# A change to a kernel

A Trainium2 kernel in raw Bass. Each change is traced through the code before it is run; then its result is given, and at the end why.

## The inputs

From the reference program:

~~~python
kernel_name = 'mk_gnn_resnorm_d4_gnn_r64_1de653'
~~~

The reference program's inputs, by name, type and shape:

~~~text
x: float32 [100000, 32]
src: int32 [25000]
dst: int32 [25000]
edge_attr_16: float32 [25000, 16]
edge_attr_32: float32 [25000, 32]
edge_weight: float32 [25000]
L0_gnn_W1: float32 [48, 64]
L0_gnn_b1: float32 [64]
L0_gnn_W2: float32 [64, 32]
L0_gnn_b2: float32 [32]
L1_gnn_w: float32 [4, 32, 32]
L1_gnn_fc_w: float32 [1, 64]
L1_gnn_fc_b: float32 [1]
L1_gnn_bias: float32 [32]
L2_gnn_weight: float32 [32, 32]
L3_gnn_eps: float32 [5]
L3_gnn_W1: float32 [5, 32, 32]
L3_gnn_b1: float32 [5, 32]
L3_gnn_W2: float32 [5, 32, 32]
L3_gnn_b2: float32 [5, 32]
~~~

## The kernel

This version passes the check below. Parts that the changes do not touch are left out, as marked.

~~~python
from contextlib import ExitStack
import concourse.bass as bass
from concourse import mybir
F32 = mybir.dt.float32
I32 = mybir.dt.int32
U8 = mybir.dt.uint8
I8 = mybir.dt.int8
BF16 = mybir.dt.bfloat16
ALU = mybir.AluOpType
ACT = mybir.ActivationFunctionType
AXX = mybir.AxisListType.X
P = 128
NODES, EDGES, F = 100000, 25000, 32
C = P // F
NT = -(-EDGES // (C * P))
J = NT * P
ROWS = C * J
KB = 7
NB = NT // KB
W = KB * P
SUB = 8
SW = J // SUB
HEADS = 4
PARTS = 3
HALF = 32768
SC = HALF // P
EP, ER = 125, 200
ATT = 16 + 32 + 1 + 1
ROW4 = 2 * F
NEG = -1.0e30
EPS = 1e-5
SPLIT, PAD, FAR = 51000.0, 110000.0, 30000.0
HID = 64
GINE = 1
NL = 3 + GINE
DJ = NODES // C
DW = 512
DR = DW // P
ND = -(-DJ // DW)
EARLY = 5
DL = 3
BG = 7
NW = 9 * C + 5
N_CONST = 12
assert SUB * HEADS == F and SW * SUB == J and NT % KB == 0 and ROWS % (P * BG) == 0
STEPS = {
    "turn_in": (1, 1, 0, 0, 0), "ln_rows": (2, 3, 1, 1, 0), "rows_out": (1, 1, 0, 0, 1), "ln": (2, 3, 1, 0, 0),
    "mlp": (2, 1, 1, 0, 0), "edge": (4, 4, 1, 0, 0), "score": (1, 1, 0, 0, 0), "attend": (8, 0, 5, 0, 0),
    "scale": (1, 1, 1, 0, 0), "to_row4": (2, 2, 1, 0, 0), "from_row4": (2, 4, 0, 0, 0), "final": (1, 3, 2, 0, 0),
}
D_PE, D_ACT, D_DVE, D_STEPS = 4, 12, 9, 10
def dense_order():
    order = []
    for k in range(D_STEPS * (-(-ND // DL)) + 6):
        for lane in range(DL):
            u, n = divmod(k - 3 * lane, D_STEPS)
            if u >= 0 and DL * u + lane < ND:
                order.append((DL * u + lane, n))
    return order
FILL = (0, 35, 7)
class Count:
    def __init__(self, pe=0, act=0, dve=0, load=0, store=0):
        self.pe, self.act, self.dve, self.load, self.store = pe, act, dve, load, store
def count_steps():
    before, now = {}, [(0,) * 5, (0,) * 5]
    def step(lane, kind, *key):
        assert key not in before
        before[key] = Count(*now[lane])
        now[lane] = tuple(a + b for a, b in zip(now[lane], STEPS[kind]))
    for b in range(NB):
        step(b % 2, "turn_in", "turn", 1, b)
    for L in range(3):
        if L == 1:
            step(0, "score", "score", 0)
        for b in range(SUB if L == 1 else NB):
            step(b % 2, ("edge", "attend", "scale")[L], "msg", L, b)
        before["sums", L] = Count(*now[1])
        for b in range(NB):
            step(b % 2, "rows_out", "table", L, b)
        if L == 0:
            for b in range(NB):
                step(b % 2, "turn_in", "turn", 0, b)
        before["back", L] = Count(*now[1])
        for b in range(NB):
            step(b % 2, "ln", "local", L, b)
        for b in range(NB):
            step(b % 2, "ln_rows", "other", L, b)
            if L == 2:
                step(b % 2, "to_row4", "to4", b)
                step(b % 2, "mlp", "last", 0, b)
                step(b % 2, "final", "final", 0, b)
    for b in range(NB):
        step(b % 2, "from_row4", "from4", b)
    before["sums", 3] = before["back", 3] = Count(*now[1])
    for b in range(NB):
        step(b % 2, "mlp", "last", 1, b)
        step(b % 2, "final", "final", 1, b)
    return before, now
def build(nc, x, src, dst, ea16, ea32, ew, w1a, b1a, w2a, b2a, watt, fcw, fcb, batt, wz, wzt, eps, wg, bg, out):
    ctx = ExitStack()
    with ctx:
        def sb(name, shape, dt=F32):
            return ctx.enter_context(nc.sbuf_tensor(name, shape, dt))
        def sem(name):
            return ctx.enter_context(nc.semaphore(name))
        def dram(name, shape, dt=F32):
            return nc.dram_tensor(name, shape, dt, kind="Internal").ap()
        attN = dram("attN", (EDGES, ATT))
        attS = dram("attS", (ROWS, ATT))
        row4 = dram("row4", (ROWS, ROW4))
        table = dram("table", (ROWS, F))
        upd = dram("upd", (ROWS, F))
        sorted_d = [dram(f"sorted{i}", (HALF + 2, 1)) for i in range(2)]
        list_d = dram("list", (HALF, 1))
        mask_d = [dram(f"mask{i}", (2, ROWS), U8) for i in range(2)]
        big = sb("big", [P, 4 * J])
        S, D, T1, T2 = (big[:, i * J:(i + 1) * J] for i in range(4))
        rest = sb("rest", [P, J])
        EA = rest[:, :]
        at = [0]
        def part(n):
            a = rest[:, at[0]:at[0] + n]
            at[0] += n
            assert at[0] <= J
            return a
        flips = part(16 * 2 * SC // 4).bitcast(I8).rearrange("p (k w) -> p k w", k=16)
        va, vb, t0, t1, t2, t3 = (part(2 * SC) for _ in range(6))
        srt = [part(SC), part(SC)]
        iop = part(SC)
        nat32, nat16, nat_w = big[0:EP, 0:6400], big[0:EP, 6400:9600], big[0:EP, 9600:9800]
        nat_dst, nat_src = (big[0:EP, a:a + 200].bitcast(I32) for a in (9800, 10000))
        index2, gray = (big[:, a:a + 2 * SC].bitcast(I32) for a in (10240, 10752))
        nat_att = big[0:EP, 2 * J:2 * J + ER * ATT]
        NS, NE, PF, QB = (sb(n, [P, J], U8) for n in ("not_start", "not_end", "first_seg", "last_seg"))
        RI = [sb(f"rows{i}", [P, W]) for i in range(2)]
        AB = [sb(f"arg{i}", [P, W]) for i in range(2)]
        HB = [sb(f"hid{i}", [P, W]) for i in range(2)]
        X3 = [sb(f"res{i}", [P, W]) for i in range(2)]
        RA = sb("edge_rows", [P, KB * C * ATT])
        mask8 = RA[:, 0:98].bitcast(U8).rearrange("p (m f) -> p m f", m=2)
        G = [RA[:, i * BG * F:(i + 1) * BG * F] for i in range(4)]
        ident = sb("ident", [P, P])
        center = sb("center", [P, P])
        mean = sb("mean", [P, P])
        shf = sb("shf", [P, P])
        shb = sb("shb", [P, P])
        ltri = part(P)
        wA = sb("wA", [P, 2, P])
        wE = sb("wE", [64, 2, P])
        wB = sb("wB", [P, 2, P])
        wH = sb("wH", [P, 4, P])
        wSc = rest[:, 0:2 * SUB * P].rearrange("p (s q m) -> p s q m", s=2, q=SUB)
        wSel = rest[0:PARTS * C * HEADS, 2 * SUB * P:2 * SUB * P + HEADS * P // 2].bitcast(BF16).rearrange("p (h m) -> p h m", h=HEADS)
        marks = rest[0:PARTS * C * HEADS, 3 * SUB * P:3 * SUB * P + C * HEADS]
        proj = sb("proj", [P, 2 * HEADS])
        e32, hm, hmt = sb("piece_marks", [P, F]), sb("head_marks", [P, HEADS]), sb("head_rows", [HEADS, P])
        ends, run = sb("ends", [P, 2 * F]), sb("running", [HEADS, 3 * F + 1])
        wZ = sb("wZ", [P, 2, P])
        wG = sb("wG", [P, 2 * GINE, P])
        wX = sb("wX", [P, GINE, P])
        cols = sb("cols", [P, 32])
        zero_c, eps_c, cb_c, fcb_c, b1a_c, b2a_c, batt_c = (cols[:, i:i + 1] for i in range(7))
        carry, ctmp, spare, eps2_c = (cols[:, i:i + 1] for i in range(7, 11))
        bg_c = cols[:, 11:11 + 2 * GINE]
        eps_g = cols[:, 21:21 + GINE]
        rs_c = cols[:, 26:28]
        cy_c = cols[:, 28:30]
        rm_c = cols[:, 30:32]
        fcr = sb("fcr", [P, 2 * F])
        cb_row = sb("cb_row", [P, F])
        wat = sb("wat", [P, 4 * F])
        wtmp = part(4 * F)
        packed = X3[0][:, 0:SW].bitcast(U8).rearrange("p (m w) -> p m w", m=4)
        ns8, ne8, pf8, qb8 = (packed[:, m, :] for m in range(4))
        sc_, mx_, tm_, sm_ = (T1[:, m * SW:(m + 1) * SW] for m in range(4))
        cut = T1[:, SW:SW + PARTS * SW // 2].bitcast(BF16).rearrange("p (a w) -> p a w", a=PARTS)
        parts = T1[0:PARTS * C * HEADS, 4 * SW:4 * SW + SUB * SW // 2].bitcast(BF16).rearrange("p (k w) -> p k w", k=SUB)
        rowb = X3[0][0:1, 0:2 * P + 1]
        sG, dG, jI = (sb(n, [P, C * NT], I32) for n in ("src_id", "dst_id", "src_row"))
        sU = sb("src_end", [P, C * NT], I32)
        dUI = sb("dst_end", [P, C * NT], I32)
        home, frm = sb("home", [P, C * NT], I32), sb("from", [P, C * NT], I32)
        pos1, eid = sb("position", [P, C * NT], I32), sb("edge_id", [P, C * NT], I32)
        eI = frm
        ps = [[ctx.enter_context(nc.psum_tensor(f"ps{l}{u}", [P, 1024], F32)) for u in range(2)] for l in range(2)]
        pi = ps[1][1]
        pc = ps[1][1][:, W:W + P]
        dR, dA, dH, dX = ([S[:, (4 * l + i) * DW:(4 * l + i + 1) * DW] for l in range(DL)] for i in range(4))
        dP = [[(ps[0][0], ps[0][1], ps[1][0])[l][:, u * DW:(u + 1) * DW] for u in range(2)] for l in range(DL)]
        inv = sb("inverse", [P, max(DL * 4 * DR, 2 * KB * C)])
        consts = sem("consts")
        w_zero = sem("weights_cleared")
        w_in = sem("weights_in")
        src_in = sem("src_in")
        nat_in = sem("natural_in")
        nat_rows = sem("natural_rows")
        attn_out = sem("attn_out")
        ready = sem("weights_ready")
        wz_mm = sem("wz_mm")
        turn_rdy, turned = sem("turn_ready"), sem("turned")
        small_rdy, small_mm = sem("small_ready"), sem("small_mm")
        dchain = sem("dve_chain")
        srt_rdy = sem("sorted_ready")
        srt_out = sem("sorted_out")
        nb_in = sem("neighbours_in")
        pieces_in = sem("pieces_in")
        mask_rdy, mask_out, mask_in = sem("mask_ready"), sem("mask_out"), sem("mask_in")
        idx_rdy = sem("index_ready")
        pool_ok = sem("pool_chain")
        ga = [sem("att_rows0"), sem("att_rows1")]
        dcol = sem("dst_col")
        atts_out = [sem("atts_out0"), sem("atts_out1")]
        gx = [sem("x_src_rows"), sem("x_dst_rows")]
        pe_n = [sem("pe_lane0"), sem("pe_lane1")]
        act_n = [sem("act_lane0"), sem("act_lane1")]
        dve_n = [sem("dve_lane0"), sem("dve_lane1")]
        ld_n = [sem("load_lane0"), sem("load_lane1")]
        st_n = [sem("store_lane0"), sem("store_lane1")]
        ra_in = sem("edge_rows_in")
        dpe, dact, ddve, dld, dst_ = ([sem(f"dense_{n}{l}") for l in range(DL)] for n in ("pe", "act", "dve", "load", "store"))
        e_rdy, e_exp = sem("exp_ready"), sem("exp_done")
        att_rdy, parts_in = sem("att_ready"), sem("att_parts_in")
        fix_n = sem("prefix_ready")
        tot_n = sem("total_ready")
        cr_rdy, cr_mm, cr_used = sem("carry_ready"), sem("carry_shifted"), sem("carry_used")
        gs = [sem(f"picked_in{i}") for i in range(C * NT // BG)]
        ss = [sem(f"put_out{i}") for i in range(C * NT // BG)]
        upd_n = sem("updates_out")
        zeroed = sem("zeroed")
        r4_out = [sem("row4_out0"), sem("row4_out1")]
        table_out = sem("table_out")
        g4 = [sem("row4_in0"), sem("row4_in1")]
        fin = sem("final_put")
        block = ctx.enter_context(nc.Block())
        def blk(t, b, w=W):
            return t[:, b * w:(b + 1) * w]
        def rows128(t, b):
            return t.rearrange("(b k p c) w -> b p k (c w)", b=NB, k=KB, p=P, c=C)[b]
        def xrows(t, i):
            j0 = min(i * DW, DJ - DW)
            return t.rearrange("(j c) f -> j (c f)", c=C)[j0:j0 + DW, :].rearrange("(p r) q -> p (r q)", r=DR)
        NA = KB * C * ATT
        att_buf = [T1[:, i * NA:(i + 1) * NA] for i in range(2)]
        N4 = KB * C * ROW4
        r4_buf = [T1[:, i * N4:(i + 1) * N4] for i in range(2)]
        g4_buf = [T2[:, i * N4:(i + 1) * N4] for i in range(2)]
        before, _ = count_steps()
        order = dense_order()
        def kview(t):
            return t.rearrange("p (k w) -> p k w", k=KB)
        def dense_blocks(l):
            return -(-(ND - l) // DL)
        def uses(b):
            return b // 2
        @block.sync
        def _(sp):
            sp.dma_start(nat_src, src.rearrange("(p r) -> p r", r=ER)).then_inc(src_in, 16)
            sp.dma_start(nat_dst, dst.rearrange("(p r) -> p r", r=ER)).then_inc(nat_in, 16)
            sp.dma_start(nat_w, ew.rearrange("(p r) -> p r", r=ER)).then_inc(nat_in, 16)
            sp.dma_start(nat16, ea16.rearrange("(p r) w -> p (r w)", r=ER)).then_inc(nat_in, 16)
            sp.dma_start(nat32, ea32.rearrange("(p r) w -> p (r w)", r=ER)).then_inc(nat_in, 16)
            sp.wait_ge(consts, N_CONST)
            sp.wait_ge(w_zero, 1)
            n = 0
            def win(o, i):
                nonlocal n
                sp.dma_start(o, i).then_inc(w_in, 16)
                n += 1
            def column(v):
                return v.rearrange("(f o) -> f o", o=1)
            with nc.allow_non_contiguous_dma(reason="small weights"):
                for c in range(C):
                    q = slice(F * c, F * c + F)
                    g, h = divmod(c, 2)
                    win(wA[q, g, HID * h:HID * h + HID], w1a[0:F, :])
                    win(wE[16 * c:16 * c + 16, g, HID * h:HID * h + HID], w1a[F:F + 16, :])
                    win(wB[HID * h:HID * h + HID, g, q], w2a)
                    win(wat[q, :], watt.rearrange("f h o -> f (h o)"))
                    win(wZ[q, 0, q], wzt)
                    win(wG[q, :, q], wg[:, 8:10, :])
                    win(bg_c[q, :], bg[:, 8:10])
                    win(b2a_c[q, :], column(b2a))
                    win(batt_c[q, :], column(batt))
                for h in range(2):
                    win(b1a_c[HID * h:HID * h + HID, :], column(b1a))
                win(fcr[:, :], fcw.to_broadcast([P, 2 * F]))
                win(fcb_c, fcb.rearrange("(o w) -> o w", o=1).to_broadcast([P, 1]))
                win(eps_g, eps.rearrange("(o w) -> o w", o=1)[:, 4:5].to_broadcast([P, GINE]))
            assert n == NW
            sp.wait_ge(nat_rows, 4)
            sp.dma_start(attN.rearrange("(p r) w -> p (r w)", r=ER), nat_att).then_inc(attn_out, 16)
            for b in range(NB):
                sp.dma_start(upd.rearrange("(b p r) w -> b p (r w)", b=NB, p=P)[b], RI[0][:, :]).then_inc(zeroed, 16)
            with nc.allow_non_contiguous_dma(reason="end marks"):
                for i in range(2):
                    sp.dma_start(sorted_d[i][0:1, :], zero_c[0:1, :]).then_inc(zeroed, 16)
                    sp.dma_start(sorted_d[i][HALF + 1:HALF + 2, :], zero_c[0:1, :]).then_inc(zeroed, 16)
            sp.wait_ge(zeroed, 16 * (NB + 4))
            def after_sort(i, k):
                sp.wait_ge(srt_rdy, k)
                sp.dma_start(sorted_d[i][1:HALF + 1, :].rearrange("(p f) o -> p (f o)", p=P), srt[i]).then_inc(srt_out, 16)
                sp.wait_ge(srt_out, 16 * k)
                base = sorted_d[i].rearrange("n o -> (n o)")
                for off, o in ((1, t0), (2, t1)):
                    sp.dma_start(o[0:98, 0:256].rearrange("q (g p) -> q g p", g=2),
                                 base[off:off + ROWS].rearrange("(g q p) -> q g p", g=2, q=98)).then_inc(nb_in, 16)
                for off, o in ((0, t2[:, 0:196]), (1, t2[:, 256:452]), (2, t3[:, 0:196])):
                    sp.dma_start(o, base[off:off + ROWS].rearrange("(p f) -> p f", p=P)).then_inc(nb_in, 16)
            def masks_out(i):
                sp.wait_ge(mask_rdy, i + 1)
                with nc.allow_non_contiguous_dma(reason="rows of 196 bytes"):
                    sp.dma_start(mask_d[i].rearrange("m (p f) -> p m f", p=P), mask8).then_inc(mask_out, 16)
                sp.wait_ge(mask_out, 16 * (i + 1))
            def masks_in(i):
                for m, o in ((0, NS), (1, NE)):
                    for c in range(C):
                        sp.dma_start(o[F * c:F * c + F, :],
                                     mask_d[i][m:m + 1, c * J:(c + 1) * J].to_broadcast([F, J])).then_inc(mask_in, 16)
            def after_list(i, k):
                sp.wait_ge(srt_rdy, k)
                sp.dma_start(list_d.rearrange("(p f) o -> p (f o)", p=P), t0[:, 0:256]).then_inc(srt_out, 16)
                sp.wait_ge(srt_out, 16 * k)
                sp.dma_start(t1[0:98, 0:256].rearrange("q (g p) -> q g p", g=2),
                             list_d.rearrange("n o -> (n o)")[0:ROWS].rearrange("(g q p) -> q g p", g=2, q=98)).then_inc(nb_in, 16)
            after_sort(0, 1)
            masks_out(0)
            masks_in(0)
            for b in range(NB):
                sp.wait_ge(ga[b % 2], 16 * C * KB * (uses(b) + 1))
                sp.dma_start(rows128(attS, b), kview(att_buf[b % 2])).then_inc(atts_out[b % 2], 16)
            after_sort(1, 2)
            masks_out(1)
            after_list(0, 3)
            for i in range(2):
                sp.wait_ge(atts_out[i], 16 * uses(NB + 1 - i))
            def lane_done(l, n):
                if n.pe:
                    sp.wait_ge(pe_n[l], n.pe)
                if n.act:
                    sp.wait_ge(act_n[l], n.act)
                if n.store:
                    sp.wait_ge(st_n[l], 16 * n.store)
            def load(l, n, ap):
                lane_done(l, n)
                sp.dma_start(kview(RI[l][:, :]) if len(ap.shape) == 3 else RI[l][:, :], ap).then_inc(ld_n[l], 16)
            def store(l, n, ap):
                sp.wait_ge(act_n[l], n.act + 1)
                sp.dma_start(ap, kview(RI[l][:, :]) if len(ap.shape) == 3 else RI[l][:, :]).then_inc(st_n[l], 16)
            def edge_rows(b, free):
                free(b)
                sp.dma_start(kview(RA[:, :]), rows128(attS, b)).then_inc(ra_in, 16)
            def read4(b):
                if b:
                    sp.wait_ge(dve_n[(b - 1) % 2], before["to4", b - 1].dve + 1)
                else:
                    sp.wait_ge(pe_n[1], before["other", 2, 1].pe)
            for L in range(3):
                def read_before(b):
                    if b:
                        sp.wait_ge(act_n[(b - 1) % 2], before["msg", L, b - 1].act + 1)
                if L in (0, 2):
                    for b in range(NB):
                        edge_rows(b, read_before)
                else:
                    sp.wait_ge(att_rdy, 1)
                    for a in range(PARTS):
                        for c in range(C):
                            row = (a * C + c) * HEADS
                            for k in range(SUB):
                                q = F * c + HEADS * k
                                sp.dma_start(parts[row:row + HEADS, k, :], cut[q:q + HEADS, a, :]).then_inc(parts_in, 16)
                for b in range(NB):
                    store(b % 2, before["table", L, b], rows128(table, b))
                for b in range(2):
                    sp.wait_ge(st_n[b], 16 * (before["table", L, NB - 2 + (NB - b) % 2].store + 1))
                sp.sem_inc(table_out, 1)
                if L == 0:
                    for m, o in ((0, ns8), (1, ne8)):
                        sp.dma_start(o, mask_d[0][m].rearrange("(k o w) -> k o w", o=1, w=SW).to_broadcast([F, HEADS, SW])).then_inc(pieces_in, 16)
                sp.wait_ge(upd_n, L + 1)
                for b in range(NB):
                    if L == 2:
                        edge_rows(b, read4)
                    if L < 2 or b < 2:
                        load(b % 2, before["other", L, b], rows128(upd, b))
                    if L == 2:
                        sp.wait_ge(act_n[b % 2], before["to4", b].act + 2)
                        sp.dma_start(rows128(row4, b), kview(r4_buf[b % 2])).then_inc(r4_out[b % 2], 16)
                        if b + 2 < NB:
                            sp.wait_ge(pe_n[b % 2], before["other", L, b].pe + 1)
                            sp.dma_start(kview(RI[b % 2][:, :]), rows128(upd, b + 2)).then_inc(ld_n[b % 2], 16)
            masks_in(1)
            sp.wait_ge(fin, 16 * 2 * C * NT)
        @block.gpsimd
        def _(pool):
            done = [0]
            def const(i):
                done[0] += 1
                i.then_inc(consts, 1)
                pool.wait_ge(consts, done[0])
            def bands(t, c, value):
                q = slice(F * c, F * c + F)
                const(nc.gpsimd.memset(t[q, q], value))
            for i, (t, value) in enumerate(((ident, 0.0), (ltri, 1.0), (mean, 0.0))):
                nc.gpsimd.memset(t[:, :], value).then_inc(pool_ok, 1)
                pool.wait_ge(pool_ok, i + 1)
            const(nc.gpsimd.affine_select(out=ident[:, :], in_=ident[:, :], compare_op=ALU.not_equal, fill=1.0,
                                          base=0, pattern=[[-1, P]], channel_multiplier=1))
            const(nc.gpsimd.affine_select(out=ltri[:, :], in_=ltri[:, :], compare_op=ALU.is_gt, fill=0.0,
                                          base=0, pattern=[[1, P]], channel_multiplier=-1))
            for c in range(C):
                bands(mean, c, 1.0 / F)
            const(nc.gpsimd.iota(index2[:, 0:SC], pattern=[[1, SC]], base=0, channel_multiplier=SC))
            const(nc.gpsimd.iota(index2[:, SC:2 * SC], pattern=[[1, SC]], base=HALF, channel_multiplier=SC))
            const(nc.gpsimd.iota(pos1[:, :], pattern=[[P, C * NT]], base=1, channel_multiplier=1))
            const(nc.gpsimd.iota(eid[:, :], pattern=[[1, C * NT]], base=0, channel_multiplier=ER))
            const(nc.gpsimd.iota(frm[:, 0:4], pattern=[[1, 4]], base=ER - 4, channel_multiplier=ER))
            const(nc.gpsimd.memset(cols[:, :], 0.0))
            assert done[0] == N_CONST
            def gather(o, t, index, m, signal):
                nc.gpsimd.indirect_dma_start(
                    out=o, out_offset=None, in_=t, in_offset=bass.IndirectOffsetOnAxis(ap=index[:, m:m + 1], axis=0),
                    bounds_check=t.shape[0] - 1, oob_is_err=False).then_inc(signal, 16)
            def scatter(t, index, m, i, signal):
                nc.gpsimd.indirect_dma_start(
                    out=t, out_offset=bass.IndirectOffsetOnAxis(ap=index[:, m:m + 1], axis=0), in_=i, in_offset=None,
                    bounds_check=t.shape[0] - 1, oob_is_err=False).then_inc(signal, 16)
            def tiles(b):
                return [(k * C + c, c * NT + b * KB + k) for k in range(KB) for c in range(C)]
            pool.wait_ge(attn_out, 16)
            pool.wait_ge(idx_rdy, 1)
            for b in range(NB):
                if b >= 2:
                    pool.wait_ge(atts_out[b % 2], 16 * uses(b))
                    pool.wait_ge(dcol, b - 1)
                for i, m in tiles(b):
                    gather(att_buf[b % 2][:, i * ATT:(i + 1) * ATT], attN, eI, m, ga[b % 2])
            pool.wait_ge(dcol, NB + 1)
            for b in range(NB):
                for i, m in tiles(b):
                    gather(D[:, b * W + i * F:b * W + (i + 1) * F], x, dG, m, gx[1])
            for b in range(NB):
                for i, m in tiles(b):
                    gather(T2[:, b * W + i * F:b * W + (i + 1) * F], x, sG, m, gx[0])
            first = []
            def updates(L):
                pool.wait_ge(table_out, L + 1)
                nb = C * NT // BG
                if L == 0:
                    pool.wait_ge(idx_rdy, 3)
                    for i in range(nb):
                        first.append(pool.value_load(home[0:1, i * BG:i * BG + 1], min_val=0, max_val=65535))
                for i in range(nb + 2):
                    if i < nb:
                        with pool.If(first[i] < ROWS):
                            if i >= 4:
# ... lines 457 to 470 left out
            def put(s, t, index, blocks):
                for b in blocks:
                    pool.wait_ge(dve_n[b % 2], before["final", s, b].dve + 2)
                    for i, m in tiles(b):
                        scatter(out, index, m, t[:, b * W + i * F:b * W + (i + 1) * F], fin)
# ... lines 476 to 489 left out
        def _(act):
            def one(i, l):
                i.then_inc(act_n[l], 1)
            def wait_pe(l, v):
                act.wait_ge(pe_n[l], v)
            def copy(l, o, i):
                one(nc.scalar.activation(o, i, ACT.Copy), l)
            def act_rows_in(l, n, o):
                wait_pe(l, n.pe + 1)
                copy(l, o, ps[l][0][:, 0:W])
            def act_rows_out(l, n, free=None):
                wait_pe(l, n.pe + 1)
                if n.store:
                    act.wait_ge(st_n[l], 16 * n.store)
                copy(l, RI[l][:, :], ps[l][1][:, 0:W])
            def act_ln(l, n, shift):
                wait_pe(l, n.pe + 1)
                one(nc.scalar.activation(HB[l][:, :], ps[l][0][:, 0:W], ACT.Square, bias=shift), l)
                wait_pe(l, n.pe + 2)
                one(nc.scalar.activation(HB[l][:, :], ps[l][1][:, 0:W], ACT.Ln, bias=eps_c), l)
                act.wait_ge(act_n[l], n.act + 2)
                one(nc.scalar.activation(HB[l][:, :], HB[l][:, :], ACT.Exp, scale=-0.5), l)
            def act_relu(l, v, o, u, bias):
                wait_pe(l, v)
                one(nc.scalar.activation(o, ps[l][u][:, 0:W], ACT.Relu, bias=bias), l)
# ... lines 515 to 525 left out
            def dense_store(i):
                l, u = i % DL, i // DL
                act.wait_ge(ddve[l], D_DVE * (u + 1))
                if i == ND - 1:
                    act.wait_ge(dst_[(i - 1) % DL], 16 * ((i - 1) // DL + 1))
                act.dma_start(xrows(out, i), dX[l]).then_inc(dst_[l], 16)
# ... lines 532 to 535 left out
                def go(o, i_, f, **k):
                    nc.scalar.activation(o, i_, f, **k).then_inc(dact[l], 1)
                def power(scale, add):
                    v = inv[:, l * 4 * DR:(l + 1) * 4 * DR]
                    go(v, v, ACT.Ln, bias=add, scale=scale)
                    act.wait_ge(dact[l], act0 + (2, 5, 11)[(1, 3, 8).index(n)])
                    go(v, v, ACT.Exp, scale=-0.5)
# ... lines 543 to 579 left out
            def turn_in(s, o):
                for b in range(NB):
                    act_rows_in(b % 2, before["turn", s, b], blk(o, b))
            def act_to4(b):
                l, n = b % 2, before["to4", b]
                o = r4_buf[l].rearrange("p (m w) -> p m w", w=ROW4)
                wait_pe(l, n.pe + 2)
                if b >= 2:
                    act.wait_ge(r4_out[l], 16 * uses(b))
                copy(l, o[:, :, F:2 * F], ps[l][1][:, 0:W].rearrange("p (m f) -> p m f", f=F))
                act.wait_ge(dve_n[l], n.dve + 1)
                one(nc.scalar.activation(o[:, :, 0:F], o[:, :, 0:F], ACT.Relu), l)
# ... lines 592 to 603 left out
            for L in range(3):
                if L == 1:
                    wait_pe(0, before["score", 0].pe + 1)
                    one(nc.scalar.activation(sc_, ps[0][0][:, 0:SW], ACT.Identity, bias=fcb_c), 0)
                    act.wait_ge(e_rdy, 1)
                    nc.scalar.activation(sc_, sc_, ACT.Exp).then_inc(e_exp, 1)
# ... lines 610 to 653 left out
        def _(pe):
            def mm(o, w, i, start=True, stop=True):
                for a, e in ((0, 512), (512, i.shape[-1])):
                    r = nc.tensor.matmul(o[:, a:e], w, i[:, a:e], start=start, stop=stop)
                return r
            def begin(l, n):
                if n.act:
                    pe.wait_ge(act_n[l], n.act)
                if n.dve:
                    pe.wait_ge(dve_n[l], n.dve)
            def turn_tiles(l, u, tile, rows=P):
                for k in range(KB):
                    r = nc.tensor.transpose(ps[l][u][0:rows, k * P:(k + 1) * P], tile(k), ident[:, :])
                r.then_inc(pe_n[l], 1)
            def pe_rows_out(l, n, t, w):
                begin(l, n)
                for k in range(KB):
                    r = nc.tensor.matmul(ps[l][1][:, k * P:(k + 1) * P], t[:, k * P:(k + 1) * P], w, start=True, stop=True)
                r.then_inc(pe_n[l], 1)
            def pe_ln_rows(l, n, t):
                begin(l, n)
                mm(ps[l][0], center[:, :], t, stop=False)
                pe.wait_ge(ld_n[l], 16 * (n.load + 1))
                for k in range(KB):
                    r = nc.tensor.matmul(ps[l][0][:, k * P:(k + 1) * P], RI[l][:, k * P:(k + 1) * P], ident[:, :],
                                         start=False, stop=k in (3, KB - 1))
                r.then_inc(pe_n[l], 1)
                pe.wait_ge(act_n[l], n.act + 1)
                mm(ps[l][1], mean[:, :], HB[l][:, :]).then_inc(pe_n[l], 1)
            def pe_ln(l, n, t, a=None, wa=None):
                begin(l, n)
                r = mm(ps[l][0], center[:, :], t, stop=a is None)
                if a is not None:
                    r = mm(ps[l][0], wa, a, start=False)
                r.then_inc(pe_n[l], 1)
                pe.wait_ge(act_n[l], n.act + 1)
                mm(ps[l][1], mean[:, :], HB[l][:, :]).then_inc(pe_n[l], 1)
            def pe_mlp(l, n, g, t, a=None):
                begin(l, n)
                r = mm(ps[l][0], wX[:, g, :], t, stop=a is None)
                if a is not None:
                    r = mm(ps[l][0], wG[:, 2 * g, :], a, start=False)
                r.then_inc(pe_n[l], 1)
                pe.wait_ge(act_n[l], n.act + 1)
                mm(ps[l][1], wG[:, 2 * g + 1, :], HB[l][:, :]).then_inc(pe_n[l], 1)
# ... lines 699 to 722 left out
            def dense_some(k):
                for i, n in order[at[0]:at[0] + k]:
                    dense(i, n)
                at[0] += k
            def pe_final(l, n, t, a):
                begin(l, n)
                for k in range(KB):
                    o = ps[l][0][:, k * P:(k + 1) * P]
                    nc.tensor.matmul(o, t[:, k * P:(k + 1) * P], center[:, :], start=True, stop=False)
                    r = nc.tensor.matmul(o, a[:, k * P:(k + 1) * P], center[:, :], start=False, stop=True)
                r.then_inc(pe_n[l], 1)
            turns = [0]
            def net_turn(t, w):
                turns[0] += 1
                pe.wait_ge(turn_rdy, turns[0])
                for a in range(0, w, P):
                    r = nc.tensor.transpose(pi[:, a:a + P], t[:, a:a + P], ident[:, :])
                r.then_inc(turned, 1)
                dense_some(FILL[0] if turns[0] <= 14 else FILL[2])
# ... lines 742 to 756 left out
            def small_wait():
                small[0] += 1
                pe.wait_ge(small_rdy, small[0])
            def index_tiles(arrays):
                small_wait()
                for o, t in enumerate(arrays):
                    for g in range(2):
                        r = nc.tensor.transpose(pi[:, 256 * o + 98 * g:256 * o + 98 * g + 98],
                                                t[0:98, g * P:(g + 1) * P], ident[0:98, 0:98])
                r.then_inc(small_mm, 1)
# ... lines 767 to 773 left out
                nc.tensor.matmul(pi[:, 2:3], shf[:, :], rs_c[:, 0:1], start=True, stop=True)
                for h in range(2):
                    r = nc.tensor.matmul(pi[0:1, 256 + h * P:256 + (h + 1) * P], rm_c[:, h:h + 1], ident[:, :], start=True, stop=True)
                r.then_inc(small_mm, 1)
                small_wait()
                for h in range(2):
                    r = nc.tensor.matmul(pi[:, 512 + h:513 + h], rowb[0:1, h * P:(h + 1) * P], ident[0:1, 0:1], start=True, stop=True)
                r.then_inc(small_mm, 1)
            pe.wait_ge(consts, N_CONST)
            net_sort(1, 15)
            index_tiles((t0, t1, t2))
            pe.wait_ge(idx_rdy, 1)
            pe.wait_ge(ready, 1)
            nc.tensor.matmul(pi[:, 0:P], wZ[:, 0, :], center[:, :], start=True, stop=True)
            nc.tensor.matmul(pi[:, 2 * P:2 * P + F], wtmp[:, :], center[:, 0:F], start=True, stop=True)
            nc.tensor.matmul(pi[:, P:P + 1], center[:, :], batt_c, start=True, stop=True).then_inc(wz_mm, 1)
            pe.wait_ge(ready, 2)
            for b in range(NB):
                dense_some(FILL[1])
            net_sort(1, 15)
            index_tiles((t0, t1, t2))
            net_join()
            net_sort(2, 16)
            index_tiles((t0, t2))
            dense_some(len(order))
            pe.wait_ge(idx_rdy, 3)
            pe.wait_ge(ready, 3)
            for l in range(DL):
                pe.wait_ge(dact[l], D_ACT * dense_blocks(l))
                pe.wait_ge(ddve[l], D_DVE * dense_blocks(l))
            def turn_in(s, rows):
                pe.wait_ge(gx[s], 16 * C * NT)
                for b in range(NB):
                    begin(b % 2, before["turn", s, b])
                    turn_tiles(b % 2, 0, lambda k: rows[:, b * W + k * P:b * W + (k + 1) * P])
            turn_in(1, D)
            shifts = [0]
            def carries(w):
                for i in range(C - 1):
                    if shifts[0]:
                        pe.wait_ge(cr_used, shifts[0])
                    shifts[0] += 1
                    pe.wait_ge(cr_rdy, shifts[0])
                    nc.tensor.matmul(pc[:, 0:1], w[:, :], ctmp, start=True, stop=True).then_inc(cr_mm, 1)
                pe.wait_ge(cr_used, shifts[0])
            def carries_packed(back):
                for turn in range(2):
                    if shifts[0]:
                        pe.wait_ge(cr_used, shifts[0])
                    shifts[0] += 1
                    pe.wait_ge(cr_rdy, shifts[0])
                    if turn == 0:
                        r = nc.tensor.matmul(pc[0:HEADS, 0:2 * F], hm[:, :], ends[:, :], start=True, stop=True)
                    else:
                        r = nc.tensor.matmul(pc[:, 2 * F:3 * F], hmt[:, :], run[:, 2 * F + back:3 * F + back], start=True, stop=True)
                    r.then_inc(cr_mm, 1)
                pe.wait_ge(cr_used, shifts[0])
            for L in range(3):
                fb, bb = (T2, T1) if L == 1 else (T1, T2)
                if L == 1:
                    pe.wait_ge(ready, 4)
                    begin(0, before["score", 0])
                    begin(1, before["msg", 1, 1])
                    for q in range(SUB):
                        for side, t in enumerate((S, D)):
                            r = mm(ps[0][0], wSc[:, side, q, :], blk(t, q, SW), start=q + side == 0, stop=q + side == SUB)
                    r.then_inc(pe_n[0], 1)
                    for back in range(4):
                        carries_packed(back % 2)
                for b in range(SUB if L == 1 else NB):
                    l, n = b % 2, before["msg", L, b]
                    if L == 0:
                        begin(l, n)
                        pe.wait_ge(act_n[l], n.act + 1)
                        turn_tiles(l, 0, lambda k: HB[l][:, k * 64:(k + 1) * 64], 64)
                        for g in range(2):
                            o = ps[l][1 - g]
                            pe.wait_ge(act_n[l], n.act + 2)
                            mm(o, wA[:, g, :], blk(D, b), stop=False)
                            mm(o, wE[:, g, :], AB[l][0:64, :], start=False).then_inc(pe_n[l], 1)
                        pe.wait_ge(act_n[l], n.act + 4)
                        mm(ps[l][1], wB[:, 0, :], HB[l][:, :], stop=False)
                        mm(ps[l][1], wB[:, 1, :], X3[l][:, :], start=False).then_inc(pe_n[l], 1)
                    elif L == 1:
                        begin(l, n)
                        pe.wait_ge(parts_in, 16 * PARTS * C * SUB)
                        for h in range(4):
                            if h:
                                pe.wait_ge(dve_n[l], n.dve + h)
                            mm(ps[l][0], wSel[:, h, :], parts[:, b, :]).then_inc(pe_n[l], 1)
                            pe.wait_ge(dve_n[l], n.dve + h + 1)
                            mm(ps[l][1], wH[:, h, :], HB[l][:, 0:SW], start=(h == 0), stop=(h == 3)).then_inc(pe_n[l], 1)
                    elif L == 2:
                        begin(l, n)
                        pe.wait_ge(act_n[l], n.act + 1)
                        turn_tiles(l, 0, lambda k: HB[l][:, k * P:(k + 1) * P])
                wa = wZ[:, 1, :] if L == 2 else center[:, :]
                begin(1, before["sums", L])
                carries(shf)
                for b in range(NB):
                    pe.wait_ge(fix_n, L * NB + b + 1)
                    pe_rows_out(b % 2, before["table", L, b], blk(fb, b), wa)
                if L == 0:
                    turn_in(0, T2)
                begin(1, before["back", L])
                carries(shb)
                for b in range(NB):
                    pe.wait_ge(tot_n, L * NB + b + 1)
                    pe_ln(b % 2, before["local", L, b], blk(S, b), blk(bb, b), wa)
                for b in range(NB):
                    pe_ln_rows(b % 2, before["other", L, b], blk(D, b))
                    if L == 2:
                        l = b % 2
                        begin(l, before["to4", b])
                        for u, t in enumerate((S, D)):
                            turn_tiles(l, u, lambda k: t[:, b * W + k * P:b * W + (k + 1) * P])
                        pe_mlp(l, before["last", 0, b], 0, blk(S, b))
                        pe_final(l, before["final", 0, b], blk(S, b), AB[l])
            for b in range(NB):
                l, n = b % 2, before["from4", b]
                begin(l, n)
                pe.wait_ge(act_n[l], n.act + 2)
                for v, rows in enumerate((HB[l], X3[l])):
                    turn_tiles(l, v, lambda k: rows[:, k * P:(k + 1) * P])
            begin(1, before["sums", 3])
            carries(shf)
            carries(shb)
            for b in range(NB):
                l = b % 2
                pe.wait_ge(tot_n, 3 * NB + b + 1)
                pe_mlp(l, before["last", 1, b], 0, blk(D, b), blk(T2, b))
                pe_final(l, before["final", 1, b], blk(D, b), AB[l])
        @block.vector
        def _(dve):
            v = nc.vector
            chain = [0]
            def link(i):
                chain[0] += 1
                i.then_inc(dchain, 1)
                dve.wait_ge(dchain, chain[0])
            for t in (wA, wE, wB, wH, wZ, wG):
                v.memset(t[:, :, :], 0.0)
            link(v.memset(RI[0][:, :], 0.0))
            dve.sem_inc(w_zero, 1)
            dve.wait_ge(consts, N_CONST)
            link(v.tensor_scalar(gray, index2, 1, None, ALU.logical_shift_right))
            link(v.tensor_tensor(gray, gray, index2, ALU.bitwise_xor))
            for k in range(1, 17):
                i, s = (index2, 1) if k == 1 else (gray, k - 1)
                link(v.tensor_scalar(t0.bitcast(I32), i, s, 1, ALU.logical_shift_right, ALU.bitwise_and))
                link(v.tensor_scalar(flips[:, k - 1, :], t0.bitcast(I32), -2.0, 1.0, ALU.mult, ALU.add))
            link(v.tensor_scalar(iop, index2[:, 0:SC], 1.0, None, ALU.add))
            def pack(field, low, o):
                link(v.tensor_copy(o.bitcast(I32), field))
                link(v.tensor_copy(low.bitcast(I32), low))
                link(v.tensor_scalar(o.bitcast(I32), o.bitcast(I32), 15, None, ALU.logical_shift_left))
                link(v.tensor_tensor(o.bitcast(I32), o.bitcast(I32), low.bitcast(I32), ALU.bitwise_or))
            def encode(key, pay, o, a, b):
                link(v.tensor_scalar(a, key, SPLIT, None, ALU.is_lt))
                link(v.tensor_scalar(b, key, -2.0, 181559.0, ALU.mult, ALU.add))
                link(v.tensor_tensor(b, b, a, ALU.mult))
                link(v.scalar_tensor_tensor(out=key, in0=key, scalar=-50744.0, in1=b, op0=ALU.add, op1=ALU.add))
                link(v.tensor_scalar(b, pay, -2.0, 32767.0, ALU.mult, ALU.add))
                link(v.tensor_tensor(b, b, a, ALU.mult))
                link(v.tensor_tensor(pay, pay, b, ALU.add))
                pack(key, pay, o)
            def field_of(bits, o):
                link(v.tensor_scalar(o.bitcast(I32), bits.bitcast(I32), 15, None, ALU.logical_shift_right))
                link(v.tensor_copy(o, o.bitcast(I32)))
            def decode(bits, field, low, a, b):
                field_of(bits, field)
# ... lines 945 to 953 left out
            def to_row(pos, o, a):
                link(v.tensor_scalar(o, pos, 4.0, None, ALU.mult))
                for c in range(1, C):
                    link(v.tensor_scalar(a, pos, float(c * J), float(C * J - 1), ALU.is_ge, ALU.mult))
                    link(v.tensor_tensor(o, o, a, ALU.subtract))
# ... lines 959 to 964 left out
                def by_row(t):
                    return t.rearrange("p (m f) -> p m f", f=F)
                def go(i_):
                    i_.then_inc(ddve[l], 1)
# ... lines 969 to 990 left out
            def dense_some(k):
                for i, n in order[at[0]:at[0] + k]:
                    dense(i, n)
                at[0] += k
            turns = [0]
            def net_turn(cur, o, w):
                turns[0] += 1
                dve.sem_inc(turn_rdy, 1)
                dense_some(owed[0])
                owed[0] = FILL[0] if turns[0] <= 14 else FILL[2]
                dve.wait_ge(turned, turns[0])
                link(v.tensor_copy(o[:, 0:w], pi[:, 0:w]))
            def compare(i, o, w, s):
                a = i[:, 0:w].rearrange("p (g two s) -> p g two s", two=2, s=s)
                b = o[:, 0:w].rearrange("p (g two s) -> p g two s", two=2, s=s)
                v.tensor_tensor(b[:, :, 0, :], a[:, :, 0, :], a[:, :, 1, :], ALU.min)
                link(v.tensor_tensor(b[:, :, 1, :], a[:, :, 0, :], a[:, :, 1, :], ALU.max))
                if owed[0]:
                    dense_some(1)
                    owed[0] -= 1
# ... lines 1011 to 1039 left out
            def small_mms():
                dense_some(owed[0])
                owed[0] = 0
                small[0] += 1
                dve.sem_inc(small_rdy, 1)
                dve.wait_ge(small_mm, small[0])
# ... lines 1046 to 1097 left out
            for s in range(2):
                link(v.tensor_tensor(wtmp[:, :].rearrange("p (h o) -> p h o", h=4), wat[:, :].rearrange("p (h o) -> p h o", h=4),
                                     fcr[:, s * F:(s + 1) * F].rearrange("p (h o) -> p h o", h=1).to_broadcast([P, 4, F]), ALU.mult))
                link(v.tensor_reduce(proj[:, s * HEADS:(s + 1) * HEADS], wtmp[:, :].rearrange("p (h o) -> p h o", h=4), AXX, ALU.add))
            link(v.tensor_scalar(eps_g, eps_g, 1.0, None, ALU.add))
            for g in range(GINE):
# ... lines 1104 to 1113 left out
            def read_masks(i):
                dve.wait_ge(mask_in, 16 * 2 * C * (i + 1))
                link(v.memset(NE[P - F:P, J - 1:J], 0.0))
                v.tensor_tensor_scan(PF[:, :], NS[:, :], NS[:, :], 1.0, ALU.mult, ALU.min)
                link(v.tensor_tensor_scan(QB[:, ::-1], NE[:, ::-1], NE[:, ::-1], 1.0, ALU.mult, ALU.min))
# ... lines 1119 to 1215 left out
            dense_some(len(order))
            link(v.tensor_reduce(marks, ident[0:PARTS * C * HEADS, 0:PARTS * C * HEADS].rearrange("p (a m) -> p m a", a=PARTS), AXX, ALU.add))
            v.tensor_copy(wSel.rearrange("p h (c f) -> p c h f", f=F),
                          marks.rearrange("p (c h o) -> p c h o", c=C, o=1).to_broadcast([PARTS * C * HEADS, C, HEADS, F]))
            link(v.memset(wSc[:, :, :, :], 0.0))
            for side in range(2):
                for c in range(C):
                    q = slice(F * c, F * c + F)
                    for k in range(SUB):
                        a = F * c + HEADS * k
                        v.tensor_copy(wSc[q, side, k, a:a + HEADS], proj[q, side * HEADS:(side + 1) * HEADS])
            v.tensor_reduce(e32[:, :], ident[:, :].rearrange("p (k h) -> p k h", h=HEADS), AXX, ALU.add)
            v.tensor_reduce(hm[:, :], ident[:, :].rearrange("p (k h) -> p h k", h=HEADS), AXX, ALU.add)
            link(v.tensor_copy(hmt[:, :].rearrange("p (k h) -> p k h", h=HEADS),
                               ident[0:HEADS, 0:HEADS].rearrange("p (o h) -> p o h", o=1).to_broadcast([HEADS, F, HEADS])))
            dve.sem_inc(ready, 1)
            def one(i, l):
                i.then_inc(dve_n[l], 1)
            def ln_out(l, n, o, shift):
                dve.wait_ge(act_n[l], n.act + 3)
                one(v.scalar_tensor_tensor(out=o, in0=ps[l][0][:, 0:W], scalar=shift, in1=HB[l][:, :],
                                           op0=ALU.add, op1=ALU.mult), l)
            def mlp_out(l, n, g, o):
                dve.wait_ge(pe_n[l], n.pe + 2)
                one(v.tensor_scalar(o, ps[l][1][:, 0:W], bg_c[:, 2 * g + 1:2 * g + 2], 0.0, ALU.add, ALU.max), l)
# ... lines 1241 to 1256 left out
            def scan_block(o, i, mask, b, back, w=W):
                d = slice(None, None, -1) if back else slice(None)
                first = b == (NB - 1 if back else 0)
                at = (b + 1) * w if back else b * w - 1
                link(v.tensor_tensor_scan(blk(o, b, w)[:, d], blk(mask, b, w)[:, d], blk(i, b, w)[:, d],
                                          0.0 if first else o[:, at:at + 1], ALU.mult, ALU.add))
            def lift(mask, o):
                link(v.tensor_scalar(o, mask, -NEG, NEG, ALU.mult, ALU.add))
            def packed_scan(o, i, mask, prod, largest, back):
                d = slice(None, None, -1) if back else slice(None)
                at = slice(0, 1) if back else slice(SW - 1, SW)
                none = NEG if largest else 0.0
                ops = (ALU.add, ALU.max) if largest else (ALU.mult, ALU.add)
# ... lines 1270 to 1278 left out
                dve.wait_ge(cr_mm, shifts[0])
                link(v.tensor_copy(run[:, 0:2 * F], pc[0:HEADS, 0:2 * F]))
                dve.sem_inc(cr_used, 1)
                if largest:
# ... lines 1283 to 1298 left out
            def sum_fix(o, prod, b):
                return v.scalar_tensor_tensor(out=blk(o, b), in0=blk(prod, b), scalar=carry, in1=blk(o, b),
                                              op0=ALU.mult, op1=ALU.add)
            def back_sums(o, i):
                for b in reversed(range(NB)):
                    link(v.scalar_tensor_tensor(out=blk(o, b), in0=blk(NE, b), scalar=0.0, in1=blk(i, b),
                                                op0=ALU.is_equal, op1=ALU.mult))
                    scan_block(o, o, NE, b, True)
                carries(o[:, 0:1], QB[:, 0:1], False)
            def final(s, t, b):
                l = b % 2
                mlp_out(l, before["last", s, b], 0, AB[l][:, :])
                n = before["final", s, b]
                s_ = inv[:, l * KB * C:(l + 1) * KB * C]
                dve.wait_ge(act_n[l], n.act + 1)
                one(v.tensor_reduce(s_, HB[l][:, :].rearrange("p (m f) -> p m f", f=F), AXX, ALU.add), l)
                dve.wait_ge(act_n[l], n.act + 3)
                one(v.tensor_tensor(blk(t, b).rearrange("p (m f) -> p m f", f=F), ps[l][0][:, 0:W].rearrange("p (m f) -> p m f", f=F),
                                    s_.rearrange("p (m o) -> p m o", o=1).to_broadcast([P, KB * C, F]), ALU.mult), l)
            def to4(b):
                l, n = b % 2, before["to4", b]
                dve.wait_ge(pe_n[l], n.pe + 1)
                if b >= 2:
                    dve.wait_ge(r4_out[l], 16 * uses(b))
                dve.wait_ge(ra_in, 16 * (2 * NB + b + 1))
                one(v.tensor_tensor(r4_buf[l].rearrange("p (m w) -> p m w", w=ROW4)[:, :, 0:F],
                                    ps[l][0][:, 0:W].rearrange("p (m f) -> p m f", f=F),
                                    RA[:, :].rearrange("p (m w) -> p m w", w=ATT)[:, :, 16:16 + F], ALU.add), l)
            for L in range(4):
                fb, bb = (T2, T1) if L == 1 else (T1, T2)
                if L == 1:
                    dve.wait_ge(pieces_in, 16 * 2)
                    link(v.tensor_scalar(ctmp, e32[:, F - 1:F], -1.0, 1.0, ALU.mult, ALU.add))
                    link(v.tensor_tensor(ne8[:, SW - 1:SW], ne8[:, SW - 1:SW], ctmp, ALU.mult))
                    v.tensor_tensor_scan(pf8, ns8, ns8, 1.0, ALU.mult, ALU.min)
                    link(v.tensor_tensor_scan(qb8[:, ::-1], ne8[:, ::-1], ne8[:, ::-1], 1.0, ALU.mult, ALU.min))
# ... lines 1335 to 1344 left out
                    link(v.tensor_tensor(sc_, sc_, sm_, ALU.mult))
                    link(v.tensor_copy(cut[:, 0, :], sc_))
                    link(v.tensor_tensor(sc_, sc_, cut[:, 0, :], ALU.subtract))
                    link(v.tensor_copy(cut[:, 1, :], sc_))
                    v.tensor_tensor(cut[:, 2, :], sc_, cut[:, 1, :], ALU.subtract).then_inc(att_rdy, 1)
                for b in range(SUB if L == 1 else NB):
                    l, n = b % 2, before["msg", L, b] if L < 3 else None
                    if L == 0:
# ... lines 1353 to 1355 left out
                    elif L == 1:
                        for h in range(4):
                            dve.wait_ge(pe_n[l], n.pe + 2 * h + 1)
                            one(v.tensor_tensor(HB[l][:, 0:SW], blk(D, b, SW), ps[l][0][:, 0:SW], ALU.mult), l)
                        dve.wait_ge(pe_n[l], n.pe + 8)
                        one(v.tensor_copy(blk(T2, b, SW), ps[l][1][:, 0:SW]), l)
                        dve.wait_ge(dve_n[l], n.dve + 5)
                    elif L == 2:
# ... lines 1364 to 1366 left out
                    else:
                        dve.wait_ge(act_n[l], before["from4", b].act + 3)
                    scan_block(fb, fb, NS, b, False, SW if L == 1 else W)
                carries(fb[:, J - 1:J], PF[:, J - 1:J], False)
                for b in range(NB):
# ... lines 1372 to 1396 left out
def kernel(**inputs):
# ... lines 1398 to 1413 left out
    for name, v in laid:
        v = _np.ascontiguousarray(v)
        arrays[f"in_{name}"] = v
        args.append(nc.dram_tensor(f"in_{name}", v.shape, _mybir.dt.from_np(v.dtype), kind="ExternalInput").ap())
    args.append(nc.dram_tensor("out_0", (NODES, F), F32, kind="ExternalOutput").ap())
# ... lines 1419 to 1422 left out
~~~

## The check

Each version is built for the chip and then run in the instruction-level simulator with its race detector on. The run must end, and the outputs must be finite and agree with the reference within bounds. A version can fail by a data race, a semaphore race, a deadlock, NaN or inf, wrong values, a read of memory that it has not written, or a refusal by the build. The simulator fills memory that was never written with NaN and refuses most reads of bytes that still belong to an earlier tile.

## Change 1, to the kernel above

~~~diff
--- before.py
+++ after.py
@@ -366,9 +366,8 @@
                     for a in range(PARTS):
                         for c in range(C):
                             row = (a * C + c) * HEADS
-                            for k in range(SUB):
-                                q = F * c + HEADS * k
-                                sp.dma_start(parts[row:row + HEADS, k, :], cut[q:q + HEADS, a, :]).then_inc(parts_in, 16)
+                            sp.dma_start(parts[row:row + HEADS, :, :],
+                                         cut[F * c:F * c + F, a, :].rearrange("(k h) w -> h k w", h=HEADS)).then_inc(parts_in, 16)
                 for b in range(NB):
                     store(b % 2, before["table", L, b], rows128(table, b))
                 for b in range(2):
@@ -856,7 +855,7 @@
                         mm(ps[l][1], wB[:, 1, :], X3[l][:, :], start=False).then_inc(pe_n[l], 1)
                     elif L == 1:
                         begin(l, n)
-                        pe.wait_ge(parts_in, 16 * PARTS * C * SUB)
+                        pe.wait_ge(parts_in, 16 * PARTS * C)
                         for h in range(4):
                             if h:
                                 pe.wait_ge(dve_n[l], n.dve + h)
~~~

### Trace

1. The diff in order.
 - Hunk 1 (`block.sync`, `L == 1`): eight DMAs per `(a, c)` become one. The destination is `parts[row:row + HEADS, :, :]`. The source is `cut[F * c:F * c + F, a, :].rearrange("(k h) w -> h k w", h=HEADS)`. The semaphore is `parts_in`.
 - Hunk 2 (`block.tensor`, `L == 1`): the wait falls from `16 * PARTS * C * SUB` to `16 * PARTS * C`.

2. Sizes. EDGES is 25000 and C is 4, so NT = 49, J = 6272 and SW = 784. PARTS is 3, HEADS 4 and SUB 8. `parts` covers 48 partitions, each holding 8 pieces of 784 bf16. `cut` covers 128 partitions, each holding 3 pieces of 784 bf16. Both are views of `big`, whose row is 4 * 6272 = 25088 fp32, which is 100352 bytes or 50176 bf16 elements.

3. Do the semaphore counts still agree? The old loop issued 3 * 4 * 8 = 96 DMAs for 1536. The new loop issues 3 * 4 = 12 for 192, and `16 * PARTS * C` is 192. `parts_in` appears nowhere else in the printed code, so the tensor wait needs every increment. Full counts mean all data landed, so neither a short wait nor a hang arises here.

4. Does the intended mapping match? For a = 0, c = 0 the rows are 0..3. Old k = 0 reads partitions 0..3, k = 3 reads 12..15 and k = 7 reads 28..31. In `(k h)` with h = 4, partition 4k + h goes to `[h, k]`, which is the same. For a = 1, c = 2, row = 24 and the source starts at partition 64. For a = 2, c = 3, row = 44 and the source is 96..127, so the last destination partition is 47. As flat tensor indexing the rearrangement is equal to the old loop.

5. Is the destination a legal pattern? Its dim 0 is four partitions in steps of one row. The later dims step 784 and 1 elements inside the row, 6272 bf16 in all. It fills exactly `parts` in each partition, so the write side closes.

6. Are the bytes ready and free of overlap? `sp.wait_ge(att_rdy, 1)` stays before the loop. Before it, `link` orders the writes of `cut[:, 0]` and `cut[:, 1]`, and the last write, of `cut[:, 2]`, increments `att_rdy`. `cut` occupies fp32 columns 784..1959 of T1. `parts` occupies 3136..6271, so they are disjoint. The removed loop contained no wait.

7. What does the source look like as steps? Starting at partition 32c, it is h: one row of 50176 elements, count 4; k: four rows, 200704 elements, count 8; w: 1, count 784. The k dimension is not leading and steps whole partitions. The old source `cut[q:q + HEADS, a, :]` had its partitions only in dim 0.

8. Can a DMA walk partitions in that second dim? The Trainium skill, in the DMA rules, says an SBUF-side pattern whose non-leading dim steps whole partitions builds and runs but mis-addresses. The partition comes from dim 0 only, and later steps are applied inside that partition's row. Its example `(k p) f -> p k f` is this very rearrangement. The exemption it names, a destination walked through a shape register, does not cover this static source.

9. Follow a = 0, c = 0. At k = 0 the reads come from partitions 0..3, correct. At k = 1 the wanted partitions are 4..7, but the offset is 401408 bytes from partition h's start. That passes the 100352-byte row and even the 262144-byte partition stride, so unrelated bytes are addressed. At k = 7 the offset is 2809856 bytes. The same holds for all 12 DMAs, so seven of eight pieces of each are wrong.

10. Who consumes them? `mm(ps[l][0], wSel[:, h, :], parts[:, b, :])` takes piece b. Block 0 is right, while blocks 1..7 multiply D by foreign numbers. The results reach T2, the layer sums and finally `out`. If the foreign bytes were never written, NaN or a refused access would appear instead. What lies there cannot be formed from the printed lines.

11. Weighing. Counts, destination, readiness and disjointness close. The source pattern is the one fault, and it is independent of schedule. The forecast is wrong attention weights, hence wrong values. Less likely are a refused operand or access, or NaN. A simulator that takes the pattern as flat tensor indices would give the old result, which is the remaining way to pass.

Verdict before the run: it gives wrong values (chance of passing: 32 in 100).

### Result

The version was refused by the build.

~~~text
AssertionError: Cannot rearrange SBTensorHandle or PSumTensorHandle across different partitions
  line 1418, in kernel: build(nc, *args)
  line 255, in build: @block.sync
  line 370, in _: cut[F * c:F * c + F, a, :].rearrange("(k h) w -> h k w", h=HEADS)).then_inc(parts_in, 16)
~~~

## Trying a fix

Steps 7 and 8 found it: the `AssertionError` at line 370 refuses the source rearrangement `(k h) w -> h k w`, splitting SBUF partitions of `cut`. A repair must regroup elsewhere; a DRAM copy permits it and keeps twelve loads into `parts`.

~~~diff
--- before.py
+++ after.py
@@ -114,4 +114,5 @@
         list_d = dram("list", (HALF, 1))
         mask_d = [dram(f"mask{i}", (2, ROWS), U8) for i in range(2)]
+        cut_d = dram("att_cut", (P, PARTS * SW), BF16)
         big = sb("big", [P, 4 * J])
         S, D, T1, T2 = (big[:, i * J:(i + 1) * J] for i in range(4))
@@ -221,4 +222,5 @@
         e_rdy, e_exp = sem("exp_ready"), sem("exp_done")
         att_rdy, parts_in = sem("att_ready"), sem("att_parts_in")
+        cut_out = sem("att_cut_out")
         fix_n = sem("prefix_ready")
         tot_n = sem("total_ready")
@@ -364,9 +366,11 @@
                 else:
                     sp.wait_ge(att_rdy, 1)
+                    sp.dma_start(cut_d.rearrange("p (a w) -> p a w", a=PARTS), cut[:, :, :]).then_inc(cut_out, 16)
+                    sp.wait_ge(cut_out, 16)
                     for a in range(PARTS):
                         for c in range(C):
                             row = (a * C + c) * HEADS
                             sp.dma_start(parts[row:row + HEADS, :, :],
-                                         cut[F * c:F * c + F, a, :].rearrange("(k h) w -> h k w", h=HEADS)).then_inc(parts_in, 16)
+                                         cut_d[F * c:F * c + F, a * SW:(a + 1) * SW].rearrange("(k h) w -> h k w", h=HEADS)).then_inc(parts_in, 16)
                 for b in range(NB):
                     store(b % 2, before["table", L, b], rows128(table, b))
~~~

The store keeps SBUF partitions in dim 0, and only the DRAM source is regrouped. The wait for 16 on `cut_out` puts the store before all twelve loads, which still give `parts_in` its 192. The later wait in `block.tensor` therefore also covers the read of `cut`. New risks are one DRAM tensor, one semaphore and the three-dimensional DRAM pattern; each has a like in the kernel, so a pass is expected. Chance of passing: 90 in 100.

The patched version passed the check.

The run confirms the regrouping through `cut_d`; the patched version was not run on a chip. The patch cures the fault, because the split `(k h) w -> h k w` now acts on `cut_d`, and in the changed DMAs no SBUF operand steps partitions outside dim 0. It gives up the direct move from `cut` to `parts`: one store and a wait on `cut_out` come first, so thirteen DMAs replace the kernel's ninety-six, where the change wanted twelve. "A repair must regroup elsewhere" is too strong: separate DMAs with whole partition slices also serve.

## Why change 1 failed

The rule that decides the case is the builder's: a rearrangement of an SBUF or PSUM handle may not go across partitions, and this one splits the partition dimension and moves a part of it behind dim 0. The Trainium skill's DMA rules describe the same kind of pattern and advise doing the blocking with separate DMAs or on the DRAM side. Before the change the lines were protected by taking `cut[q:q + HEADS, a, :]`, one contiguous partition slice per piece, with no rearrangement in the call; the one that makes `cut`, `"p (a w) -> p a w"`, leaves the partitions whole.

On a chip. The build refuses this version, so no program exists and nothing reaches a chip.

The trace in hindsight. Steps 7 and 8 reached the right expression and the right property. Step 8 gives the DMA rule rightly; the error is to take its "builds and runs" as settling that this call would build, as steps 9 to 11 then do. The forecast of wrong values in step 11 followed from it and left a refused operand as less likely.

The printed code pointed that way. Every other printed `rearrange` on an SBUF view keeps the partition dimension first and whole, as in `"p (k w) -> p k w"` or `"q (g p) -> q g p"`. Those that split the leading dimension, such as `rows128`, act on DRAM tensors. The patched version follows that pattern by splitting the rows of `cut_d`.

Steps 9 and 10, on foreign bytes and values in `out`, describe a program that was never made. The offsets 401408 and 2809856 are correct arithmetic for k = 1 and k = 7, but no run used them. The counts in steps 2, 3, 4 and 6 hold.

To carry over. When a change puts a `rearrange` on an SBUF or PSUM view, for a merged DMA or for anything else, check whether the pattern splits or moves the partition dimension. If it does, and the view is of a raw Bass handle as here (`SBTensorHandle` or `PSumTensorHandle`, as the message puts it), expect this builder to refuse the call; for a DMA, do the regrouping on a DRAM tensor or in separate DMAs.
